# A change to a kernel

A Trainium2 kernel in raw Bass for eight cores. Each change is traced through the code before it is run; then its result is given, and at the end why.

## The inputs

From the reference program:

~~~python
kernel_name = 'mk_seq_postln_d1_jaxref_2048_bd54ba'
def setup_inputs(seed: int = 0):
    np.random.seed(seed)
    _w = jnp.asarray
    def _L0_attn_setup():
        import jax, jax.numpy as jnp
        import numpy as np
        B, T, D = (4, 2048, 2048)
        HS, NH, NG = (128, 16, 4)
        R = NH // NG
        key = jax.random.key(seed)
        ks = jax.random.split(key, 8)
        s = 0.02
        return {'x': jax.random.normal(ks[0], (B, T, D), dtype=jnp.float32), 'WQ': jax.random.normal(ks[1], (HS * NH, D), dtype=jnp.float32) * s, 'bQ': jax.random.normal(ks[2], (HS * NH,), dtype=jnp.float32) * s, 'WK': jax.random.normal(ks[3], (HS * NG, D), dtype=jnp.float32) * s, 'bK': jax.random.normal(ks[4], (HS * NG,), dtype=jnp.float32) * s, 'WV': jax.random.normal(ks[5], (HS * NG, D), dtype=jnp.float32) * s, 'bV': jax.random.normal(ks[6], (HS * NG,), dtype=jnp.float32) * s, 'proj': jax.random.normal(ks[7], (HS * NH, D), dtype=jnp.float32) * s}
    _L0_attn_in = _L0_attn_setup()
    def _L0_ffn_setup():
        import jax, jax.numpy as jnp
        import numpy as np
        HIDDEN = 2048
        INTER = 5632
        B, S = (2, 2048)
        def _ternary(key, shape):
            return jax.random.randint(key, shape, -1, 2).astype(jnp.float32)
        key = jax.random.key(seed)
        ks = jax.random.split(key, 7)
        x = jax.random.normal(ks[0], (B, S, HIDDEN), dtype=jnp.float32)
        gate_w = _ternary(ks[1], (INTER, HIDDEN))
        up_w = _ternary(ks[2], (INTER, HIDDEN))
        down_w = _ternary(ks[3], (HIDDEN, INTER))
        gate_s = jax.random.uniform(ks[4], (INTER,), minval=0.01, maxval=0.1, dtype=jnp.float32)
        up_s = jax.random.uniform(ks[5], (INTER,), minval=0.01, maxval=0.1, dtype=jnp.float32)
        down_s = jax.random.uniform(ks[6], (HIDDEN,), minval=0.01, maxval=0.1, dtype=jnp.float32)
        return {'x': x, 'gate_w': gate_w, 'up_w': up_w, 'down_w': down_w, 'gate_s': gate_s, 'up_s': up_s, 'down_s': down_s}
    _L0_ffn_in = _L0_ffn_setup()
    _d = {
        "L0_attn_x": _L0_attn_in["x"],
        "L0_attn_WQ": _L0_attn_in["WQ"],
        "L0_attn_bQ": _L0_attn_in["bQ"],
        "L0_attn_WK": _L0_attn_in["WK"],
        "L0_attn_bK": _L0_attn_in["bK"],
        "L0_attn_WV": _L0_attn_in["WV"],
        "L0_attn_bV": _L0_attn_in["bV"],
        "L0_attn_proj": _L0_attn_in["proj"],
        "L0_ffn_gate_w": _L0_ffn_in["gate_w"],
        "L0_ffn_up_w": _L0_ffn_in["up_w"],
        "L0_ffn_down_w": _L0_ffn_in["down_w"],
        "L0_ffn_gate_s": _L0_ffn_in["gate_s"],
        "L0_ffn_up_s": _L0_ffn_in["up_s"],
        "L0_ffn_down_s": _L0_ffn_in["down_s"],
    }
    _x0 = _d["L0_attn_x"]
    _d["L0_attn_x"] = jax.random.normal(jax.random.fold_in(jax.random.key(seed), 1), (2, 4096, 2048), dtype=_x0.dtype)
    del _x0
    return _d
~~~

## The kernel

This version passes the check below. Parts that the changes do not touch are left out, as marked.

~~~python
import math
import numpy as np
import ml_dtypes
import concourse.bass as bass
import concourse.mybir as mybir
from concourse.bass_utils import run_bass_kernel_spmd
F32 = mybir.dt.float32
BF16 = mybir.dt.bfloat16
AF = mybir.ActivationFunctionType
OP = mybir.AluOpType
AX = mybir.AxisListType
D = 2048
CT = 16
DQ = 512
T = 4096
NQ = 1024
NT = 8
IT = 44
EPS = 1e-5
RSQ = math.sqrt(128.0)
NEG = -1.0e30
BASE = 16512
KB = 1024
class Prog:
    def __init__(self, nc):
        self.nc = nc
        self.sems = {}
        self.cnt = {}
        self.q = {"sync": [], "gpsimd": [], "scalar": [], "tensor": [], "vector": []}
        self.own = {"tensor": "pe", "vector": "ve", "scalar": "se", "gpsimd": "ge"}
    def sem(self, name):
        if name not in self.sems:
            self.sems[name] = self.nc.alloc_semaphore(name)
            self.cnt[name] = 0
        return name
    def op(self, eng, fn, waits=(), inc=True):
        name = self.sem(self.own[eng]) if inc else None
        self.q[eng].append((fn, [w for w in waits if w is not None], name, 1))
        if not inc:
            return None
        self.cnt[name] += 1
        return (name, self.cnt[name])
    def pe(self, fn, waits=(), inc=False):
        return self.op("tensor", fn, waits, inc)
    def ve(self, fn, waits=(), inc=True):
        return self.op("vector", fn, waits, inc)
    def se(self, fn, waits=(), inc=True):
        return self.op("scalar", fn, waits, inc)
    def dma(self, eng, fn, sem, waits=()):
        name = self.sem(sem)
        self.q[eng].append((fn, [w for w in waits if w is not None], name, 16))
        self.cnt[name] += 16
        return (name, self.cnt[name])
    def wait(self, eng, waits):
        self.q[eng].append((None, [w for w in waits if w is not None], None, 0))
    def emit(self):
        with self.nc.Block() as blk:
            for eng, items in self.q.items():
                def body(e, items=items):
                    seen = {}
                    for fn, waits, name, k in items:
                        for s, v in waits:
                            if seen.get(s, 0) < v:
                                e.wait_ge(self.sems[s], v)
                                seen[s] = v
                        if fn is not None:
                            ins = fn(e)
                            if name is not None:
                                ins.then_inc(self.sems[name], k)
# ... lines 70 to 72 left out
def build_program():
    nc = bass.Bass("TRN2", target_bir_lowering=False)
    def din(name, shape, dt=F32):
        return nc.dram_tensor(name, shape, dt, kind="ExternalInput").ap()
    xT = din("xT", [NT, 128, CT, 512])
    xq = din("xq", [NT, 128, D])
    wkd = din("wkd", [128, CT, DQ])
    wvd = din("wvd", [128, CT, DQ])
    wqd = din("wqd", [CT, 128, 4, DQ])
    prd = din("prd", [4, 4, 128, 4, 512])
# ... lines 83 to 93 left out
    outd = nc.dram_tensor("outd", [NQ, D], F32, kind="ExternalOutput").ap()
    x1fd = nc.dram_tensor("x1fd", [NQ, D], F32, kind="Internal").ap()
    out_r = outd.rearrange("(q p) o -> q p o", p=128)
    x1f_r = x1fd.rearrange("(q p) o -> q p o", p=128)
    x1f_c = x1fd.rearrange("(q p) o -> p q o", p=128)
    def sb(name, shape, dt, kb):
        return nc.alloc_sbuf_tensor_at(name, [128] + shape, dt, offset=BASE + int(kb * KB))
    KV = [80, 88, 96, 104, 112, 120, 24, 16]
    kT = [sb("kT%d" % j, [4, 512], BF16, KV[j]) for j in range(NT)]
    vv = [sb("vv%d" % j, [4, 512], BF16, KV[j] + 4) for j in range(NT)]
    wk = sb("wk", [CT, DQ], BF16, 0)
    wv = sb("wv", [CT, DQ], BF16, 64)
    wqs = sb("wqs", [CT, DQ], BF16, 152)
    xown = sb("xown", [CT, 512], BF16, 16)
    xown4 = sb("xown4", [CT, 128], BF16, 192)
    xch = [sb("xch0", [CT, 512], BF16, 32), sb("xch1", [CT, 512], BF16, 48)]
    stg = [sb("stg%d" % i, [4, 512], F32, 168 + 8 * i) for i in range(3)]
    pjs = sb("pjs", [4, D], BF16, 128)
    qT = sb("qT", [4, NQ], BF16, 144)
    qn = [sb("qn0", [DQ], BF16, 205), sb("qn1", [DQ], BF16, 196)]
    LSC = [sb("lsc0", [4, 512], F32, 32), sb("lsc1", [3, 512], F32, 40)]
    LPP = [sb("lpp0", [4, 512], BF16, 184), sb("lpp1", [3, 512], BF16, 188)]
    LZN = sb("lzn", [512], BF16, 46)
    USC = sb("usc_", [8, 512], F32, 152)
    UPP = sb("upp", [8, 512], BF16, 184)
    UZN = sb("uzn", [512], BF16, 78)
    x1b = sb("x1b", [D], BF16, 74)
    y1 = [sb("y10", [D], F32, 168), sb("y11", [D], F32, 176)]
    pt = [sb("pt%d" % i, [4, 128], BF16, 192 + i) for i in range(4)]
    zT = [sb("zT%d" % i, [4, 128], BF16, 196 + i) for i in range(4)]
    x1T = [sb("x1T0", [CT, 512], BF16, 0), sb("x1T1", [CT, 512], BF16, 16)]
    gu = [sb("gu%d" % i, [2, CT, 128], BF16, 32 + 8 * i) for i in range(4)]
# ... lines 126 to 130 left out
    dsb = [sb("dsb0", [512], F32, 200), sb("dsb1", [512], F32, 202)]
    bvb = sb("bvb", [DQ], F32, 200)
    bqb = sb("bqb", [DQ], F32, 202)
    msk = sb("msk", [512], BF16, 204)
    o = 206.0
    def small(name, shape, dt=F32, size=4):
        nonlocal o
        t = sb(name, shape, dt, o)
        o += -(-math.prod(shape) * size // 32) * 32 / KB
        return t
# ... lines 141 to 149 left out
    rec = small("rec", [NT])
    st = small("st", [2, 4, 6])
    mv = small("mv", [2, 2])
    ve_ = small("vpe", [2])
    lnv = small("lnv", [2])
    rstd = small("rstd", [2])
# ... lines 156 to 159 left out
    bank = [nc.alloc_psum_tensor("pb%d" % i, [128, 512], F32) for i in range(8)]
    bankb = [b[:].bitcast(BF16) for b in bank]
    P = Prog(nc)
    bf = [None] * 8
    t_wk, t_wv = [None] * CT, [None] * CT
    t_x = [[None] * CT for _ in range(NT)]
    def load_piece(dst, src, lo, hi, sem, table, waits=()):
        tk = P.dma("gpsimd", lambda e: e.dma_start(out=dst[:, lo:hi, :], in_=src[:, lo:hi, :]),
                   sem, waits)
        for ct in range(lo, hi):
            table[ct] = tk
    def load_x(j, waits):
        for p in range(4):
            load_piece(xch[j % 2], xT[j], 4 * p, 4 * p + 4, "x%d_%d" % (j % 2, p), t_x[j],
                       waits if p == 0 else ())
    cuts0 = [0, 1, 2, 4, 6, 8, 10, 12, 14, 16]
    for p, (lo, hi) in enumerate(zip(cuts0, cuts0[1:])):
        load_piece(wk, wkd, lo, hi, "wk%d" % p, t_wk)
        load_piece(xch[0], xT[0], lo, hi, "xa%d" % p, t_x[0])
        load_piece(wv, wvd, lo, hi, "wv%d" % p, t_wv)
    load_x(1, [t_x[0][10]])
    t_c = {}
    def const(nm, dst, src, waits=()):
        t_c[nm] = P.dma("sync", lambda e: e.dma_start(out=dst, in_=src), "c_" + nm, waits)
    const("bkc", bkc[:], bkd)
    const("bq16", bq16[:], bqd, [t_x[0][4]])
    for nm, dst, src in (("idb", idb[:], idbd), ("msk", msk[:], mskd), ("gsc", gsc[:], gsd),
                         ("usc", usc[:], usd), ("bvb", bvb[:], bvr.broadcast_to([128, DQ]))):
        const(nm, dst, src)
    const("bqr", stg[0][:], bqr.unsqueeze(0).broadcast_to([128, 4, DQ]), [t_x[1][15]])
    t_bqc = P.ve(lambda e: e.tensor_reduce(bqc[:], bq16[:], axis=AX.X, op=OP.add), [t_c["bq16"]])
    t_stg = [None, None, None]
    t_wq, t_pj = [None] * CT, [None] * 16
    fold_q = []
    def stage(src, table, i, dst, b, gate=None):
        tl = P.dma("sync", lambda e: e.dma_start(out=stg[b][:], in_=src), "stg%d" % b,
                   [t_stg[b], gate])
        fold_q.append((b, tl, table, i, dst))
    def fold():
        b, tl, table, i, dst = fold_q.pop(0)
        t1 = P.ve(lambda e: e.tensor_add(stg[b][:, 0:2, :], stg[b][:, 0:2, :], stg[b][:, 2:4, :]),
                  [tl])
        t_stg[b] = table[i] = P.ve(
            lambda e: e.tensor_add(dst, stg[b][:, 0, :], stg[b][:, 1, :]), [t1])
    n_wq = n_pj = 0
    def stage_wq(gate=None):
        nonlocal n_wq
        i = n_wq
        n_wq += 1
        stage(wqd[i], t_wq, i, wqs[:, i, :], (i + 1) % 3, gate)
    def stage_pj():
        nonlocal n_pj
        i = n_pj
        n_pj += 1
        g, c = i // 4, i % 4
        stage(prd[g, c], t_pj, i, pjs[:, g, c * 512:(c + 1) * 512], i % 2)
    def folds_wq(n):
        for _ in range(n):
            fold()
            if n_wq < CT:
                stage_wq()
    def folds_pj(n):
        for _ in range(n):
            fold()
            if n_pj < 16:
                stage_pj()
    t_kT = [[None] * 4 for _ in range(NT)]
    t_vv = [None] * 32
    t_own = [None] * 5
    t_qT = [None] * NT
    t_kv = [None] * NT
    def evac_k(j, dq, bk, tm):
        t_kT[j][dq] = bf[bk] = P.se(lambda e: e.activation(
            out=kT[j][:, dq, :], in_=bank[bk][:], func=AF.Identity,
            bias=bkc[:, dq:dq + 1]), [tm, t_c["bkc"]])
    def evac_v(j, sv, bk, tm):
        t_vv[j * 4 + sv] = bf[bk] = P.ve(lambda e: e.tensor_add(
            vv[j][:, sv, :], bank[bk][:], bvb[:]), [tm, t_c["bvb"]])
    def mm_k(j, dq, ct, bk, waits, inc):
        return P.pe(lambda e: e.matmul(
            bank[bk][:], wk[:, ct, dq * 128:(dq + 1) * 128], xch[j % 2][:, ct, :],
            start=(ct == 0), stop=(ct == CT - 1)), waits, inc)
    def mm_v(j, sv, ct, bk, waits, inc):
        return P.pe(lambda e: e.matmul(
            bank[bk][:], xch[j % 2][:, ct, sv * 128:(sv + 1) * 128], wv[:, ct, :],
            start=(ct == 0), stop=(ct == CT - 1)), waits, inc)
    def k_group(j, dq, bk):
        for ct in range(CT):
            tm = mm_k(j, dq, ct, bk, [t_x[j][ct], bf[bk] if ct == 0 else None], ct == CT - 1)
        evac_k(j, dq, bk, tm)
    def v_group(j, sv, bk):
        for ct in range(CT):
            tm = mm_v(j, sv, ct, bk, [t_wv[ct], bf[bk] if ct == 0 else None], ct == CT - 1)
        evac_v(j, sv, bk, tm)
        t_kv[j] = tm
    def k_outer(j):
        for ct in range(CT):
            for dq in range(4):
                tm = mm_k(j, dq, ct, dq, [t_x[j][ct], bf[dq] if ct == 0 else None], ct == CT - 1)
                if ct == CT - 1:
                    evac_k(j, dq, dq, tm)
    def own_copy(j):
        dst = xown[:, :, j * 128:(j + 1) * 128] if j < 4 else xown4[:]
        t_own[j] = P.ve(lambda e: e.tensor_copy(dst, xch[j % 2][:, :, 0:128]),
                        [t_x[j][ct] for ct in range(CT)])
    def kv_first():
        for ct in range(CT):
            last = ct == CT - 1
            for dq in range(4):
                tm = mm_k(0, dq, ct, dq, [t_wk[ct], t_x[0][ct]], last)
                if last:
                    evac_k(0, dq, dq, tm)
            for sv in range(4):
                tm = mm_v(0, sv, ct, 4 + sv, [t_wv[ct]], last)
                if last:
                    evac_v(0, sv, 4 + sv, tm)
        t_kv[0] = tm
        own_copy(0)
    def q_batch():
        for ct in range(CT):
            for dq in range(4):
                tm = P.pe(lambda e, ct=ct, dq=dq: e.matmul(
                    bank[dq][:], wqs[:, ct, dq * 128:(dq + 1) * 128], xown[:, ct, :],
                    start=(ct == 0), stop=(ct == CT - 1)),
                    [t_wq[ct], t_own[3], bf[dq]] if ct == 0 else [t_wq[ct]], ct == CT - 1)
                if ct == CT - 1:
                    t_qT[0] = bf[dq] = P.se(lambda e, dq=dq: e.activation(
                        out=qT[:, dq, 0:512], in_=bank[dq][:], func=AF.Identity,
                        bias=bqc[:, dq:dq + 1]), [tm, t_bqc])
        for i in range(1, 4):
            t_qT[i] = t_qT[0]
    t_qn = [None] * NT
    t_bqb = None
    def q_tile(i, bk):
        src = xown4[:] if i == 4 else xch[i % 2][:, :, 0:128]
        for ct in range(CT):
            tm = P.pe(lambda e, ct=ct: e.matmul(
                bank[bk][:], src[:, ct, :], wqs[:, ct, :],
                start=(ct == 0), stop=(ct == CT - 1)),
                [bf[bk], t_wq[CT - 1], t_own[4]] if ct == 0 else (), ct == CT - 1)
        if i > 4:
            t_kv[i] = tm
        t_qn[i] = bf[bk] = P.ve(lambda e: e.tensor_add(qn[i % 2][:], bank[bk][:], bqb[:]),
                                [tm, t_bqb, t_qT[i - 2]])
    def q_turn(i, bk):
        for dq in range(4):
            tm = P.pe(lambda e, dq=dq: e.transpose(
                bankb[bk][:, dq * 128:(dq + 1) * 128], qn[i % 2][:, dq * 128:(dq + 1) * 128],
                idb[:]), [bf[bk], t_qn[i], t_c["idb"]] if dq == 0 else (), dq == 3)
        t_qT[i] = bf[bk] = P.se(lambda e: e.activation(
            out=qT[:, :, i * 128:(i + 1) * 128],
            in_=bankb[bk][:, 0:512].rearrange("p (d t) -> p d t", d=4), func=AF.Copy), [tm])
    kv_first()
    stage_wq(t_x[1][15])
    stage_wq()
    for j in range(1, 7):
        load_x(j + 1, [t_kv[j - 1], t_own[j - 1] if j - 1 <= 4 else None])
        if j == 1:
            k_outer(j)
        else:
            for dq in range(4):
                k_group(j, dq, dq)
                if j == 6 and dq == 0:
                    q_turn(5, 6)
                    q_turn(4, 7)
        for sv in range(4):
            v_group(j, sv, 4 + sv)
        if j <= 4:
            own_copy(j)
        if j == 1:
            t = P.ve(lambda e: e.tensor_add(stg[0][:, 0:2, :], stg[0][:, 0:2, :], stg[0][:, 2:4, :]),
                     [t_c["bqr"]])
            t_bqb = t_stg[0] = P.ve(
                lambda e: e.tensor_add(bqb[:], stg[0][:, 0, :], stg[0][:, 1, :]), [t])
            stage_wq()
        if j < 5:
            folds_wq([0, 3, 4, 4, 5][j])
        if j == 4:
            stage_pj()
            stage_pj()
        if j == 5:
            q_batch()
            q_tile(5, 4)
            q_tile(4, 5)
            folds_pj(4)
        if j == 6:
            folds_pj(4)
    order = [3, 2, 1, 0, 7, 6, 5, 4]
    place = {i: m for m, i in enumerate(order)}
    S_BANKS, T_BANKS, Z_BANK, PJ_BANKS = [2, 3], [4, 5], 6, [7, 6]
    ns = nt = npj = npt = 0
    t_sc = {}
    t_pp = {}
    t_zn_free = None
    t_pt = [None] * 4
    t_zT = [None] * 4
    t_zTr = [None] * NT
    t_exp = [None] * NT
    t_z = [None] * NT
    t_zn = [None] * NT
    t_x1b = [None] * NT
    t_xb_free = None
    t_st1 = [None] * NT
    t_xq = [None] * NT
    t_x1T = [None] * NT
    t_stat = [None] * NT
    t_norm = [None] * NT
    t_n = [None] * NT
    def sc_of(i):
        return (USC, "u") if i > 3 else (LSC[(3 - i) % 2], (3 - i) % 2)
    def pp_of(i):
        return (UPP, "u") if i > 3 else (LPP[(3 - i) % 2], (3 - i) % 2)
    def load_xq(m):
        i = order[m]
        t_xq[i] = P.dma("sync", lambda e: e.dma_start(out=y1[m % 2][:], in_=xq[i]), "xq%d" % (m % 2),
                        [t_st1[order[m - 2]], t_x1b[order[m - 2]]] if m >= 2 else t_stg[0:2])
    def scores(i):
        nonlocal ns
        b = place[i] % 2
        buf, key = sc_of(i)
        for c in range(i, -1, -1):
            bk = S_BANKS[ns % 2]
            ns += 1
            for dq in range(4):
                tm = P.pe(lambda e, c=c, dq=dq, bk=bk: e.matmul(
                    bank[bk][:], qT[:, dq, i * 128:(i + 1) * 128], kT[c][:, dq, :],
                    start=(dq == 0), stop=(dq == 3 and c < i)),
                    [bf[bk], t_qT[i], t_kT[c][3]] if dq == 0 else (), dq == 3 and c < i)
            if c == i:
                tm = P.pe(lambda e, bk=bk: e.matmul(
                    bank[bk][:], idb[:], msk[:], start=False, stop=True), [t_c["msk"], t_c["idb"]], True)
            tv = bf[bk] = P.ve(lambda e, c=c, bk=bk: e.tensor_scalar(
                out=buf[:, i - c, :], in0=bank[bk][:], scalar1=1.0, scalar2=None,
                op0=OP.mult, op1=OP.max, accum_out=mx[:, b, c:c + 1]), [tm, t_sc.get(key)])
        tn = P.ve(lambda e: e.tensor_reduce(
            nmx[:, i:i + 1], mx[:, b, 0:i + 1], axis=AX.X, op=OP.max, negate=True), [tv])
        pb, pkey = pp_of(i)
        n = i + 1
        cuts = [(0, (n + 1) // 2, 0), ((n + 1) // 2, n, 1)] if n > 2 else [(0, n, 0)]
        te = []
        for lo, hi, h in cuts:
            te.append(P.se(lambda e, lo=lo, hi=hi, h=h: e.activation(
                out=pb[:, lo:hi, :], in_=buf[:, lo:hi, :], func=AF.Exp,
                bias=nmx[:, i:i + 1], scale=1.0, accum_out=sm[:, i, h:h + 1]), [tn, t_pp.get(pkey)]))
        t_sc[key] = te[-1]
        t_exp[i] = [te[0] if p < cuts[0][1] else te[-1] for p in range(n)]
    def turn_p(i, c):
        nonlocal nt, npt
        pb, pkey = pp_of(i)
        bk = T_BANKS[nt % 2]
        nt += 1
        r = npt % 4
        npt += 1
        for j in range(4):
            tm = P.pe(lambda e, j=j: e.transpose(
                bankb[bk][:, j * 128:(j + 1) * 128], pb[:, i - c, j * 128:(j + 1) * 128], idb[:]),
                [bf[bk], t_exp[i][i - c]] if j == 0 else (), j == 3)
        t_pp[pkey] = tm
        tv = bf[bk] = P.se(lambda e: e.activation(
            out=pt[r][:].rearrange("p j t -> p (j t)"), in_=bankb[bk][:, 0:512], func=AF.Copy),
            [tm, t_pt[r]])
        return r, tv
    def values(i, hooks=None):
        hooks = hooks or {}
        cs = list(range(i, -1, -1))
        ready = {}
        for m in range(len(cs) + 2):
            if m < len(cs):
                ready[m] = turn_p(i, cs[m])
            if m >= 2:
                c = cs[m - 2]
                r, tv = ready[m - 2]
                for j in range(4):
                    first, last = m == 2 and j == 0, m == len(cs) + 1 and j == 3
                    tm = P.pe(lambda e, c=c, r=r, j=j, first=first, last=last: e.matmul(
                        bank[Z_BANK][:], pt[r][:, j, :], vv[c][:, j, :],
                        start=first, stop=last),
                        [tv, t_vv[c * 4 + 3], bf[Z_BANK] if first else None] if j == 0 else (), j == 3)
                t_pt[r] = tm
            if m in hooks:
                hooks[m]()
        t_z[i] = tm
        zn = UZN if i > 3 else LZN
        t_zn[i] = bf[Z_BANK] = P.ve(lambda e: e.tensor_copy(zn[:], bank[Z_BANK][:]),
                                    [tm, t_zn_free])
    def turn_z(i):
        nonlocal nt, t_zn_free
        zn = UZN if i > 3 else LZN
        bk = T_BANKS[nt % 2]
        nt += 1
        for d in range(4):
            tm = P.pe(lambda e, d=d: e.transpose(
                bankb[bk][:, d * 128:(d + 1) * 128], zn[:, d * 128:(d + 1) * 128], idb[:]),
                [bf[bk], t_zn[i]] if d == 0 else (), d == 3)
        t_zn_free = tm
        t_zTr[i] = bf[bk] = P.ve(lambda e: e.tensor_copy(
            zT[i % 4][:].rearrange("p d t -> p (d t)"), bankb[bk][:, 0:512]), [tm, t_zT[i % 4]])
    def project(i):
        nonlocal npj
        b = place[i] % 2
        if i > 1:
            t1 = P.ve(lambda e: e.tensor_scalar(
                out=rec[:, i:i + 1], in0=sm[:, i, 0:1], scalar1=sm[:, i, 1:2], scalar2=RSQ,
                op0=OP.add, op1=OP.mult), [t_exp[i][-1]])
        else:
            t1 = P.ve(lambda e: e.tensor_scalar(
                out=rec[:, i:i + 1], in0=sm[:, i, 0:1], scalar1=RSQ, scalar2=None,
                op0=OP.mult), [t_exp[i][-1]])
        t_rec = P.ve(lambda e: e.reciprocal(rec[:, i:i + 1], rec[:, i:i + 1]), [t1])
        for c in range(4):
            pb = PJ_BANKS[npj % 2]
            npj += 1
            for d in range(4):
                tm = P.pe(lambda e, c=c, d=d, pb=pb: e.matmul(
                    bank[pb][:], zT[i % 4][:, d, :], pjs[:, d, c * 512:(c + 1) * 512],
                    start=(d == 0), stop=(d == 3)),
                    [bf[pb], t_zTr[i], t_pj[15]] if d == 0 else (), d == 3)
            ty = bf[pb] = P.ve(lambda e, c=c, pb=pb: e.scalar_tensor_tensor(
                out=y1[b][:, c * 512:(c + 1) * 512], in0=bank[pb][:], scalar=rec[:, i:i + 1],
                in1=y1[b][:, c * 512:(c + 1) * 512], op0=OP.mult, op1=OP.add),
                [tm, t_rec, t_xq[i]])
            ts = P.ve(lambda e, c=c: e.bn_stats(out=st[:, b, c, :], in_=y1[b][:, c * 512:(c + 1) * 512]),
                      [ty])
        t_zT[i % 4] = tm
        t1 = P.ve(lambda e: e.bn_aggr(out=mv[:, b, :], in_=st[:, b].rearrange("p a s -> p (a s)")), [ts])
        t_stat[i] = P.ve(lambda e: e.tensor_scalar(
            out=ve_[:, b:b + 1], in0=mv[:, b, 1:2], scalar1=float(EPS), scalar2=None, op0=OP.add), [t1])
    def norm_a(i):
        b = place[i] % 2
        t1 = P.se(lambda e: e.activation(out=lnv[:, b:b + 1], in_=ve_[:, b:b + 1], func=AF.Ln), [t_stat[i]])
        t1 = P.se(lambda e: e.activation(out=rstd[:, b:b + 1], in_=lnv[:, b:b + 1], func=AF.Exp,
                                         scale=-0.5), [t1])
        t_n[i] = P.ve(lambda e: e.tensor_scalar(
            out=y1[b][:], in0=y1[b][:], scalar1=mv[:, b, 0:1], scalar2=rstd[:, b:b + 1],
            op0=OP.subtract, op1=OP.mult), [t1])
        t_st1[i] = P.dma("sync", lambda e: e.dma_start(out=x1f_r[i], in_=y1[b][:]), "x1f%d" % b, [t_n[i]])
    def norm_b(i):
        m, b = place[i], place[i] % 2
        t_x1b[i] = P.se(lambda e: e.activation(out=x1b[:], in_=y1[b][:], func=AF.Copy),
                        [t_n[i], t_xb_free])
        if m + 2 < NT:
            load_xq(m + 2)
    def turn_x1(i):
        nonlocal nt, t_xb_free
        for h in range(2):
            bk = T_BANKS[nt % 2]
            nt += 1
            for d in range(8):
                tm = P.pe(lambda e, d=d, h=h, bk=bk: e.transpose(
                    bankb[bk][:, d * 128:(d + 1) * 128],
                    x1b[:, (h * 8 + d) * 128:(h * 8 + d + 1) * 128], idb[:]),
                    [bf[bk], t_x1b[i]] if d == 0 else (), d == 7)
            src = bankb[bk].rearrange("p (d t) -> p d t", d=8)
            dst = x1T[i // 4][:, h * 8:h * 8 + 8, (i % 4) * 128:(i % 4 + 1) * 128]
            if h == 0:
                ta = bf[bk] = P.se(lambda e, dst=dst, src=src: e.activation(
                    out=dst, in_=src, func=AF.Copy), [tm])
            else:
                tb = bf[bk] = P.ve(lambda e, dst=dst, src=src: e.tensor_copy(dst, src), [tm])
        t_xb_free = tm
        t_x1T[i] = [ta, tb]
# ... lines 521 to 527 left out
    def load_gu(it, waits=()):
        nonlocal ngu
        s = ngu % 4
        ngu += 1
        gu_at[it] = (s, P.dma("gpsimd", lambda e: e.dma_start(out=gu[s][:], in_=gud[it]),
                              "gu%d" % s, list(waits) + [t_gu_free[s]]))
    def half(it, tch, w, bk, more=()):
        s, tg = gu_at[it]
        xw = [t for i in range(4 * tch, 4 * tch + 4) for t in t_x1T[i]]
        for ct in range(CT):
            tm = P.pe(lambda e, ct=ct: e.matmul(
                bank[bk][:], gu[s][:, w, ct, :], x1T[tch][:, ct, :],
                start=(ct == 0), stop=(ct == CT - 1)),
                [tg, bf[bk]] + xw if ct == 0 else (), ct == CT - 1)
        t_gu_free[s] = tm
        return tm
    def unit(it, tch, gb, ub, more=(), between=None):
        nonlocal nu
        s = nu % 2
        nu += 1
        tm = half(it, tch, 0, gb)
        ta = bf[gb] = P.se(lambda e: e.activation(
            out=sil[s][:], in_=bank[gb][:], func=AF.Silu, scale=gsc[:, it:it + 1]),
            [tm, t_sil[s], t_c["gsc"], *more])
        if between is not None:
            between()
        tm = half(it, tch, 1, ub)
        t_h[it][tch] = bf[ub] = t_sil[s] = P.ve(lambda e: e.scalar_tensor_tensor(
            out=hT[tch][:, it, :], in0=bank[ub][:], scalar=usc[:, it:it + 1],
            in1=sil[s][:], op0=OP.mult, op1=OP.mult), [tm, ta, t_c["usc"], *more])
    q_tile(6, 7)
    k_group(7, 0, 0)
    folds_pj(1)
    q_turn(6, 5)
    scores(3)
    k_group(7, 1, 1)
    folds_pj(1)
    k_group(7, 2, 0)
    values(3)
    folds_pj(1)
    scores(2)
    turn_z(3)
    k_group(7, 3, 1)
    folds_pj(1)
    q_tile(7, 7)
    values(2)
    scores(1)
    turn_z(2)
    q_turn(7, 5)
    v_group(7, 0, 0)
    folds_pj(1)
    values(1)
    scores(0)
    turn_z(1)
    v_group(7, 1, 1)
    folds_pj(1)
    v_group(7, 2, 0)
    folds_pj(1)
    values(0)
    v_group(7, 3, 1)
    folds_pj(1)
    turn_z(0)
    load_xq(0)
    load_xq(1)
    FIRST = 6
    for it in range(4):
        load_gu(it, [t_z[0], t_zn_free, t_kv[7]] if it == 0 else ())
    u_more = [t_vv[31], t_qn[7]]
    scores(7)
    project(3)
    values(7, {4: lambda: norm_a(3), 7: lambda: norm_b(3)})
    project(2)
    scores(6)
    turn_x1(3)
    turn_z(7)
    values(6, {3: lambda: norm_a(2), 6: lambda: norm_b(2)})
    project(1)
    scores(5)
    turn_x1(2)
    turn_z(6)
    values(5, {3: lambda: norm_a(1), 5: lambda: norm_b(1)})
    project(0)
    scores(4)
    turn_x1(1)
    turn_z(5)
    values(4, {3: lambda: norm_a(0), 5: lambda: norm_b(0)})
    project(7)
    turn_x1(0)
    turn_z(4)
    unit(0, 0, 0, 1, u_more, lambda: (norm_a(7), norm_b(7)))
    load_gu(4)
    project(6)
    unit(1, 0, 0, 1, u_more, lambda: (norm_a(6),))
    load_gu(5)
    turn_x1(7)
    norm_b(6)
    project(5)
    unit(2, 0, 0, 1, u_more, lambda: (norm_a(5),))
    turn_x1(6)
    norm_b(5)
    project(4)
    unit(3, 0, 0, 1, u_more, lambda: (norm_a(4),))
    turn_x1(5)
    norm_b(4)
    unit(4, 0, 0, 1, u_more)
    unit(5, 0, 0, 1, u_more)
    turn_x1(4)
    att_end = [w for i in range(NT) for w in t_x1T[i]] + [t_st1[4], t_st1[5]]
    ring = [0, 1, 2, 3, 4, 5, 6, 7]
    nr = 0
    seq = [(2, 1), (3, 1), (4, 1), (5, 1)]
    again = [0, 1]
    for it in range(FIRST, IT):
        seq += [(it, 1), (it, 0)]
        if it in (12, 20):
            seq.append(((it - 12) // 8, 1))
    loads = [s[0] for n, s in enumerate(seq) if n >= 4 and s[1] == 1]
    t_dT = [None] * 44
    t_dT_free = [None] * 44
    def load_dT(s, waits):
        t_dT[s] = P.dma("gpsimd", lambda e: e.dma_start(out=dT[s % 8][:], in_=dnd[s // 11, s % 11]),
                        "dT%d" % (s % 8), waits)
    left = {}
    for it, h in seq:
        left[it] = left.get(it, 0) + 1
    for n, (it, h) in enumerate(seq):
# ... lines 654 to 674 left out
        def mm(tt, it, waits, inc):
            s = ch * 11 + it // 4
            return P.pe(lambda e: e.matmul(
                bank[tt][:], hT[tt // 4][:, it, (tt % 4) * 128:(tt % 4 + 1) * 128], dT[s % 8][:, it % 4, :],
                start=(it == 0), stop=(it == IT - 1)), waits, inc)
        cut = 40 if ch < 3 else 12
        tm = None
        for it in range(cut):
# ... lines 683 to 736 left out
    for ch in range(4):
        down(ch)
    P.wait("sync", [t_out[-1]])
    P.emit()
    return nc
def rows(c):
    b, cc = c // 4, c % 4
    return b, (np.arange(NT)[:, None] * 512 + cc * 128 + np.arange(128)[None, :]).reshape(-1)
# ... lines 745 to 748 left out
    def arr(a):
        return np.asarray(a, f32)
    def con(a):
        return np.ascontiguousarray(a)
# ... lines 753 to 756 left out
    wqd = con(WQ.reshape(4, DQ, CT, 128).transpose(2, 3, 0, 1))
    prd = con(proj.reshape(4, 4, 128, 4, 512).transpose(1, 3, 2, 0, 4))
# ... lines 759 to 792 left out
~~~

## The check

Each version is built for the chip and then run in the instruction-level simulator with its race detector on. The run must end, and the outputs must be finite and agree with the reference within bounds. A version can fail by a data race, a semaphore race, a deadlock, NaN or inf, wrong values, a read of memory that it has not written, or a refusal by the build. The simulator fills memory that was never written with NaN and refuses most reads of bytes that still belong to an earlier tile.

## Change 1, to the kernel above

~~~diff
--- before.py
+++ after.py
@@ -105,12 +105,12 @@
     wv = sb("wv", [CT, DQ], BF16, 64)
     wqs = sb("wqs", [CT, DQ], BF16, 152)
     xown = sb("xown", [CT, 512], BF16, 16)
-    xown4 = sb("xown4", [CT, 128], BF16, 192)
+    xown4 = [sb("xown4", [CT, 128], BF16, 192), sb("xown5", [CT, 128], BF16, 196)]
     xch = [sb("xch0", [CT, 512], BF16, 32), sb("xch1", [CT, 512], BF16, 48)]
     stg = [sb("stg%d" % i, [4, 512], F32, 168 + 8 * i) for i in range(3)]
     pjs = sb("pjs", [4, D], BF16, 128)
     qT = sb("qT", [4, NQ], BF16, 144)
-    qn = [sb("qn0", [DQ], BF16, 205), sb("qn1", [DQ], BF16, 196)]
+    qn = sb("qn", [DQ], BF16, 205)
     LSC = [sb("lsc0", [4, 512], F32, 32), sb("lsc1", [3, 512], F32, 40)]
     LPP = [sb("lpp0", [4, 512], BF16, 184), sb("lpp1", [3, 512], BF16, 188)]
     LZN = sb("lzn", [512], BF16, 46)
@@ -118,7 +118,7 @@
     UPP = sb("upp", [8, 512], BF16, 184)
     UZN = sb("uzn", [512], BF16, 78)
     x1b = sb("x1b", [D], BF16, 74)
-    y1 = [sb("y10", [D], F32, 168), sb("y11", [D], F32, 176)]
+    y1 = [sb("y1%d" % i, [D], F32, kb) for i, kb in enumerate((168, 176, 152, 160))]
     pt = [sb("pt%d" % i, [4, 128], BF16, 192 + i) for i in range(4)]
     zT = [sb("zT%d" % i, [4, 128], BF16, 196 + i) for i in range(4)]
     x1T = [sb("x1T0", [CT, 512], BF16, 0), sb("x1T1", [CT, 512], BF16, 16)]
@@ -177,7 +177,7 @@
         load_piece(wk, wkd, lo, hi, "wk%d" % p, t_wk)
         load_piece(xch[0], xT[0], lo, hi, "xa%d" % p, t_x[0])
         load_piece(wv, wvd, lo, hi, "wv%d" % p, t_wv)
-    load_x(1, [t_x[0][10]])
+    load_x(1, [t_x[0][12]])
     t_c = {}
     def const(nm, dst, src, waits=()):
         t_c[nm] = P.dma("sync", lambda e: e.dma_start(out=dst, in_=src), "c_" + nm, waits)
@@ -201,31 +201,34 @@
                   [tl])
         t_stg[b] = table[i] = P.ve(
             lambda e: e.tensor_add(dst, stg[b][:, 0, :], stg[b][:, 1, :]), [t1])
+        return b
     n_wq = n_pj = 0
-    def stage_wq(gate=None):
+    def stage_wq(b, gate=None):
         nonlocal n_wq
         i = n_wq
         n_wq += 1
-        stage(wqd[i], t_wq, i, wqs[:, i, :], (i + 1) % 3, gate)
-    def stage_pj():
+        stage(wqd[i], t_wq, i, wqs[:, i, :], b, gate)
+    def stage_pj(b):
         nonlocal n_pj
         i = n_pj
         n_pj += 1
         g, c = i // 4, i % 4
-        stage(prd[g, c], t_pj, i, pjs[:, g, c * 512:(c + 1) * 512], i % 2)
+        stage(prd[g, c], t_pj, i, pjs[:, g, c * 512:(c + 1) * 512], b)
     def folds_wq(n):
         for _ in range(n):
-            fold()
+            b = fold()
             if n_wq < CT:
-                stage_wq()
+                stage_wq(b)
+            else:
+                stage_pj(b)
     def folds_pj(n):
         for _ in range(n):
-            fold()
-            if n_pj < 16:
-                stage_pj()
+            b = fold()
+            if n_pj < 16 and not (b == 2 and n_pj >= 9):
+                stage_pj(b)
     t_kT = [[None] * 4 for _ in range(NT)]
     t_vv = [None] * 32
-    t_own = [None] * 5
+    t_own = [None] * 6
     t_qT = [None] * NT
     t_kv = [None] * NT
     def evac_k(j, dq, bk, tm):
@@ -259,7 +262,7 @@
                 if ct == CT - 1:
                     evac_k(j, dq, dq, tm)
     def own_copy(j):
-        dst = xown[:, :, j * 128:(j + 1) * 128] if j < 4 else xown4[:]
+        dst = xown[:, :, j * 128:(j + 1) * 128] if j < 4 else xown4[j - 4][:]
         t_own[j] = P.ve(lambda e: e.tensor_copy(dst, xch[j % 2][:, :, 0:128]),
                         [t_x[j][ct] for ct in range(CT)])
     def kv_first():
@@ -289,31 +292,34 @@
         for i in range(1, 4):
             t_qT[i] = t_qT[0]
     t_qn = [None] * NT
+    t_qn_free = None
     t_bqb = None
     def q_tile(i, bk):
-        src = xown4[:] if i == 4 else xch[i % 2][:, :, 0:128]
+        src = xown4[i - 4][:] if i < 6 else xch[i % 2][:, :, 0:128]
         for ct in range(CT):
             tm = P.pe(lambda e, ct=ct: e.matmul(
                 bank[bk][:], src[:, ct, :], wqs[:, ct, :],
                 start=(ct == 0), stop=(ct == CT - 1)),
-                [bf[bk], t_wq[CT - 1], t_own[4]] if ct == 0 else (), ct == CT - 1)
-        if i > 4:
+                [bf[bk], t_wq[CT - 1], t_own[5]] if ct == 0 else (), ct == CT - 1)
+        if i > 5:
             t_kv[i] = tm
-        t_qn[i] = bf[bk] = P.ve(lambda e: e.tensor_add(qn[i % 2][:], bank[bk][:], bqb[:]),
-                                [tm, t_bqb, t_qT[i - 2]])
+        t_qn[i] = bf[bk] = P.ve(lambda e: e.tensor_add(qn[:], bank[bk][:], bqb[:]),
+                                [tm, t_bqb, t_qn_free])
     def q_turn(i, bk):
+        nonlocal t_qn_free
         for dq in range(4):
             tm = P.pe(lambda e, dq=dq: e.transpose(
-                bankb[bk][:, dq * 128:(dq + 1) * 128], qn[i % 2][:, dq * 128:(dq + 1) * 128],
+                bankb[bk][:, dq * 128:(dq + 1) * 128], qn[:, dq * 128:(dq + 1) * 128],
                 idb[:]), [bf[bk], t_qn[i], t_c["idb"]] if dq == 0 else (), dq == 3)
+        t_qn_free = tm
         t_qT[i] = bf[bk] = P.se(lambda e: e.activation(
             out=qT[:, :, i * 128:(i + 1) * 128],
             in_=bankb[bk][:, 0:512].rearrange("p (d t) -> p d t", d=4), func=AF.Copy), [tm])
     kv_first()
-    stage_wq(t_x[1][15])
-    stage_wq()
+    stage_wq(1, t_x[1][15])
+    stage_wq(2)
     for j in range(1, 7):
-        load_x(j + 1, [t_kv[j - 1], t_own[j - 1] if j - 1 <= 4 else None])
+        load_x(j + 1, [t_kv[j - 1], t_own[j - 1]])
         if j == 1:
             k_outer(j)
         else:
@@ -321,33 +327,34 @@
                 k_group(j, dq, dq)
                 if j == 6 and dq == 0:
                     q_turn(5, 6)
+                    q_tile(4, 4)
+                if j == 6 and dq == 1:
                     q_turn(4, 7)
+        if j == 6:
+            folds_pj(2)
         for sv in range(4):
             v_group(j, sv, 4 + sv)
-        if j <= 4:
+        if j <= 5:
             own_copy(j)
         if j == 1:
             t = P.ve(lambda e: e.tensor_add(stg[0][:, 0:2, :], stg[0][:, 0:2, :], stg[0][:, 2:4, :]),
                      [t_c["bqr"]])
             t_bqb = t_stg[0] = P.ve(
                 lambda e: e.tensor_add(bqb[:], stg[0][:, 0, :], stg[0][:, 1, :]), [t])
-            stage_wq()
+            stage_wq(0)
         if j < 5:
             folds_wq([0, 3, 4, 4, 5][j])
-        if j == 4:
-            stage_pj()
-            stage_pj()
         if j == 5:
+            folds_pj(3)
             q_batch()
-            q_tile(5, 4)
-            q_tile(4, 5)
-            folds_pj(4)
+            q_tile(5, 5)
+            folds_pj(3)
         if j == 6:
-            folds_pj(4)
+            folds_pj(2)
     order = [3, 2, 1, 0, 7, 6, 5, 4]
     place = {i: m for m, i in enumerate(order)}
-    S_BANKS, T_BANKS, Z_BANK, PJ_BANKS = [2, 3], [4, 5], 6, [7, 6]
-    ns = nt = npj = npt = 0
+    S_BANKS, T_BANKS, Z_BANK = [2, 3], [4, 5, 7], 6
+    ns = nt = npt = 0
     t_sc = {}
     t_pp = {}
     t_zn_free = None
@@ -355,6 +362,7 @@
     t_zT = [None] * 4
     t_zTr = [None] * NT
     t_exp = [None] * NT
+    t_nm = [None] * NT
     t_z = [None] * NT
     t_zn = [None] * NT
     t_x1b = [None] * NT
@@ -363,16 +371,19 @@
     t_xq = [None] * NT
     t_x1T = [None] * NT
     t_stat = [None] * NT
+    t_rec = [None] * NT
     t_norm = [None] * NT
     t_n = [None] * NT
     def sc_of(i):
         return (USC, "u") if i > 3 else (LSC[(3 - i) % 2], (3 - i) % 2)
     def pp_of(i):
         return (UPP, "u") if i > 3 else (LPP[(3 - i) % 2], (3 - i) % 2)
+    buf1 = [0, 1, 0, 1, 0, 1, 2, 3]
     def load_xq(m):
-        i = order[m]
-        t_xq[i] = P.dma("sync", lambda e: e.dma_start(out=y1[m % 2][:], in_=xq[i]), "xq%d" % (m % 2),
-                        [t_st1[order[m - 2]], t_x1b[order[m - 2]]] if m >= 2 else t_stg[0:2])
+        i, b = order[m], buf1[m]
+        w = [t_st1[order[m - 2]], t_x1b[order[m - 2]]] if 2 <= m < 6 else ([t_stg[b]] if m < 2 else [t_exp[4][-1]])
+        t_xq[i] = P.dma("sync", lambda e: e.dma_start(out=y1[b][:], in_=xq[i]), "xq%d" % b,
+                        [t for t in w if t is not None])
     def scores(i):
         nonlocal ns
         b = place[i] % 2
@@ -393,7 +404,11 @@
                 op0=OP.mult, op1=OP.max, accum_out=mx[:, b, c:c + 1]), [tm, t_sc.get(key)])
         tn = P.ve(lambda e: e.tensor_reduce(
             nmx[:, i:i + 1], mx[:, b, 0:i + 1], axis=AX.X, op=OP.max, negate=True), [tv])
+        t_nm[i] = tn
+    def softmax(i):
+        buf, key = sc_of(i)
         pb, pkey = pp_of(i)
+        tn = t_nm[i]
         n = i + 1
         cuts = [(0, (n + 1) // 2, 0), ((n + 1) // 2, n, 1)] if n > 2 else [(0, n, 0)]
         te = []
@@ -406,7 +421,7 @@
     def turn_p(i, c):
         nonlocal nt, npt
         pb, pkey = pp_of(i)
-        bk = T_BANKS[nt % 2]
+        bk = T_BANKS[nt % 3]
         nt += 1
         r = npt % 4
         npt += 1
@@ -445,7 +460,7 @@
     def turn_z(i):
         nonlocal nt, t_zn_free
         zn = UZN if i > 3 else LZN
-        bk = T_BANKS[nt % 2]
+        bk = T_BANKS[nt % 3]
         nt += 1
         for d in range(4):
             tm = P.pe(lambda e, d=d: e.transpose(
@@ -454,9 +469,7 @@
         t_zn_free = tm
         t_zTr[i] = bf[bk] = P.ve(lambda e: e.tensor_copy(
             zT[i % 4][:].rearrange("p d t -> p (d t)"), bankb[bk][:, 0:512]), [tm, t_zT[i % 4]])
-    def project(i):
-        nonlocal npj
-        b = place[i] % 2
+    def reciprocal(i):
         if i > 1:
             t1 = P.ve(lambda e: e.tensor_scalar(
                 out=rec[:, i:i + 1], in0=sm[:, i, 0:1], scalar1=sm[:, i, 1:2], scalar2=RSQ,
@@ -465,44 +478,48 @@
             t1 = P.ve(lambda e: e.tensor_scalar(
                 out=rec[:, i:i + 1], in0=sm[:, i, 0:1], scalar1=RSQ, scalar2=None,
                 op0=OP.mult), [t_exp[i][-1]])
-        t_rec = P.ve(lambda e: e.reciprocal(rec[:, i:i + 1], rec[:, i:i + 1]), [t1])
-        for c in range(4):
-            pb = PJ_BANKS[npj % 2]
-            npj += 1
-            for d in range(4):
-                tm = P.pe(lambda e, c=c, d=d, pb=pb: e.matmul(
-                    bank[pb][:], zT[i % 4][:, d, :], pjs[:, d, c * 512:(c + 1) * 512],
-                    start=(d == 0), stop=(d == 3)),
-                    [bf[pb], t_zTr[i], t_pj[15]] if d == 0 else (), d == 3)
-            ty = bf[pb] = P.ve(lambda e, c=c, pb=pb: e.scalar_tensor_tensor(
-                out=y1[b][:, c * 512:(c + 1) * 512], in0=bank[pb][:], scalar=rec[:, i:i + 1],
-                in1=y1[b][:, c * 512:(c + 1) * 512], op0=OP.mult, op1=OP.add),
-                [tm, t_rec, t_xq[i]])
-            ts = P.ve(lambda e, c=c: e.bn_stats(out=st[:, b, c, :], in_=y1[b][:, c * 512:(c + 1) * 512]),
-                      [ty])
+        t_rec[i] = P.ve(lambda e: e.reciprocal(rec[:, i:i + 1], rec[:, i:i + 1]), [t1])
+    def project(i, c, pb):
+        b, h = buf1[place[i]], place[i] % 2
+        if c == 0:
+            reciprocal(i)
+        for d in range(4):
+            tm = P.pe(lambda e, d=d: e.matmul(
+                bank[pb][:], zT[i % 4][:, d, :], pjs[:, d, c * 512:(c + 1) * 512],
+                start=(d == 0), stop=(d == 3)),
+                [bf[pb], t_zTr[i], t_pj[15]] if d == 0 else (), d == 3)
+        ty = bf[pb] = P.ve(lambda e: e.scalar_tensor_tensor(
+            out=y1[b][:, c * 512:(c + 1) * 512], in0=bank[pb][:], scalar=rec[:, i:i + 1],
+            in1=y1[b][:, c * 512:(c + 1) * 512], op0=OP.mult, op1=OP.add),
+            [tm, t_rec[i], t_xq[i]])
+        ts = P.ve(lambda e: e.bn_stats(out=st[:, h, c, :], in_=y1[b][:, c * 512:(c + 1) * 512]),
+                  [ty])
         t_zT[i % 4] = tm
-        t1 = P.ve(lambda e: e.bn_aggr(out=mv[:, b, :], in_=st[:, b].rearrange("p a s -> p (a s)")), [ts])
-        t_stat[i] = P.ve(lambda e: e.tensor_scalar(
-            out=ve_[:, b:b + 1], in0=mv[:, b, 1:2], scalar1=float(EPS), scalar2=None, op0=OP.add), [t1])
+        if c == 3:
+            t1 = P.ve(lambda e: e.bn_aggr(out=mv[:, h, :], in_=st[:, h].rearrange("p a s -> p (a s)")),
+                      [ts])
+            t_stat[i] = P.ve(lambda e: e.tensor_scalar(
+                out=ve_[:, h:h + 1], in0=mv[:, h, 1:2], scalar1=float(EPS), scalar2=None, op0=OP.add),
+                [t1])
     def norm_a(i):
-        b = place[i] % 2
-        t1 = P.se(lambda e: e.activation(out=lnv[:, b:b + 1], in_=ve_[:, b:b + 1], func=AF.Ln), [t_stat[i]])
-        t1 = P.se(lambda e: e.activation(out=rstd[:, b:b + 1], in_=lnv[:, b:b + 1], func=AF.Exp,
+        b, h = buf1[place[i]], place[i] % 2
+        t1 = P.se(lambda e: e.activation(out=lnv[:, h:h + 1], in_=ve_[:, h:h + 1], func=AF.Ln), [t_stat[i]])
+        t1 = P.se(lambda e: e.activation(out=rstd[:, h:h + 1], in_=lnv[:, h:h + 1], func=AF.Exp,
                                          scale=-0.5), [t1])
         t_n[i] = P.ve(lambda e: e.tensor_scalar(
-            out=y1[b][:], in0=y1[b][:], scalar1=mv[:, b, 0:1], scalar2=rstd[:, b:b + 1],
+            out=y1[b][:], in0=y1[b][:], scalar1=mv[:, h, 0:1], scalar2=rstd[:, h:h + 1],
             op0=OP.subtract, op1=OP.mult), [t1])
         t_st1[i] = P.dma("sync", lambda e: e.dma_start(out=x1f_r[i], in_=y1[b][:]), "x1f%d" % b, [t_n[i]])
     def norm_b(i):
-        m, b = place[i], place[i] % 2
+        m, b = place[i], buf1[place[i]]
         t_x1b[i] = P.se(lambda e: e.activation(out=x1b[:], in_=y1[b][:], func=AF.Copy),
                         [t_n[i], t_xb_free])
-        if m + 2 < NT:
+        if m + 2 < 6:
             load_xq(m + 2)
     def turn_x1(i):
         nonlocal nt, t_xb_free
         for h in range(2):
-            bk = T_BANKS[nt % 2]
+            bk = T_BANKS[nt % 3]
             nt += 1
             for d in range(8):
                 tm = P.pe(lambda e, d=d, h=h, bk=bk: e.transpose(
@@ -541,7 +558,7 @@
                 [tg, bf[bk]] + xw if ct == 0 else (), ct == CT - 1)
         t_gu_free[s] = tm
         return tm
-    def unit(it, tch, gb, ub, more=(), between=None):
+    def unit(it, tch, gb, ub, more=(), between=()):
         nonlocal nu
         s = nu % 2
         nu += 1
@@ -549,90 +566,94 @@
         ta = bf[gb] = P.se(lambda e: e.activation(
             out=sil[s][:], in_=bank[gb][:], func=AF.Silu, scale=gsc[:, it:it + 1]),
             [tm, t_sil[s], t_c["gsc"], *more])
-        if between is not None:
-            between()
+        for fn in between:
+            fn()
         tm = half(it, tch, 1, ub)
         t_h[it][tch] = bf[ub] = t_sil[s] = P.ve(lambda e: e.scalar_tensor_tensor(
             out=hT[tch][:, it, :], in0=bank[ub][:], scalar=usc[:, it:it + 1],
             in1=sil[s][:], op0=OP.mult, op1=OP.mult), [tm, ta, t_c["usc"], *more])
-    q_tile(6, 7)
+    q_tile(6, 1)
     k_group(7, 0, 0)
-    folds_pj(1)
     q_turn(6, 5)
     scores(3)
+    softmax(3)
+    folds_pj(2)
     k_group(7, 1, 1)
-    folds_pj(1)
     k_group(7, 2, 0)
     values(3)
+    scores(2)
+    softmax(2)
     folds_pj(1)
-    scores(2)
     turn_z(3)
     k_group(7, 3, 1)
-    folds_pj(1)
-    q_tile(7, 7)
+    q_tile(7, 0)
     values(2)
     scores(1)
+    softmax(1)
+    folds_pj(1)
     turn_z(2)
     q_turn(7, 5)
-    v_group(7, 0, 0)
-    folds_pj(1)
+    v_group(7, 0, 1)
     values(1)
     scores(0)
+    softmax(0)
+    folds_pj(1)
     turn_z(1)
-    v_group(7, 1, 1)
+    v_group(7, 1, 0)
     folds_pj(1)
-    v_group(7, 2, 0)
-    folds_pj(1)
-    values(0)
-    v_group(7, 3, 1)
-    folds_pj(1)
-    turn_z(0)
+    v_group(7, 2, 1)
     load_xq(0)
     load_xq(1)
+    values(0)
+    v_group(7, 3, 0)
+    turn_z(0)
     FIRST = 6
     for it in range(4):
         load_gu(it, [t_z[0], t_zn_free, t_kv[7]] if it == 0 else ())
     u_more = [t_vv[31], t_qn[7]]
-    scores(7)
-    project(3)
-    values(7, {4: lambda: norm_a(3), 7: lambda: norm_b(3)})
-    project(2)
-    scores(6)
-    turn_x1(3)
-    turn_z(7)
-    values(6, {3: lambda: norm_a(2), 6: lambda: norm_b(2)})
-    project(1)
-    scores(5)
-    turn_x1(2)
-    turn_z(6)
-    values(5, {3: lambda: norm_a(1), 5: lambda: norm_b(1)})
-    project(0)
-    scores(4)
-    turn_x1(1)
-    turn_z(5)
-    values(4, {3: lambda: norm_a(0), 5: lambda: norm_b(0)})
-    project(7)
+    def part(i, c, pb):
+        return lambda: project(i, c, pb)
+    prev = None
+    for i, lo in ((7, 3), (6, 2), (5, 1), (4, 0)):
+        scores(i)
+        if prev is not None:
+            turn_x1(lo + 1)
+        softmax(i)
+        if prev is not None:
+            turn_z(prev)
+        project(lo, 0, 0)
+        project(lo, 1, 1)
+        values(i, {1: part(lo, 2, 0), 2: part(lo, 3, 1), i - 1: lambda lo=lo: norm_a(lo),
+                   i + 1: lambda lo=lo: norm_b(lo)})
+        prev = i
+    load_xq(6)
+    load_xq(7)
+    project(7, 0, 0)
+    project(7, 1, 1)
     turn_x1(0)
+    project(7, 2, 7)
+    project(7, 3, 6)
     turn_z(4)
-    unit(0, 0, 0, 1, u_more, lambda: (norm_a(7), norm_b(7)))
+    unit(0, 0, 0, 1, u_more, [lambda: norm_a(7)])
+    norm_b(7)
     load_gu(4)
-    project(6)
-    unit(1, 0, 0, 1, u_more, lambda: (norm_a(6),))
+    project(6, 0, 7)
+    project(6, 1, 6)
+    unit(1, 0, 0, 1, u_more, [part(6, 2, 7), part(6, 3, 6), lambda: turn_x1(7), lambda: norm_a(6)])
+    norm_b(6)
     load_gu(5)
-    turn_x1(7)
-    norm_b(6)
-    project(5)
-    unit(2, 0, 0, 1, u_more, lambda: (norm_a(5),))
-    turn_x1(6)
+    project(5, 0, 7)
+    project(5, 1, 6)
+    unit(2, 0, 0, 1, u_more, [part(5, 2, 7), part(5, 3, 6), lambda: turn_x1(6), lambda: norm_a(5)])
     norm_b(5)
-    project(4)
-    unit(3, 0, 0, 1, u_more, lambda: (norm_a(4),))
-    turn_x1(5)
+    project(4, 0, 7)
+    project(4, 1, 6)
+    unit(3, 0, 0, 1, u_more, [part(4, 2, 7), part(4, 3, 6), lambda: turn_x1(5), lambda: norm_a(4)])
     norm_b(4)
     unit(4, 0, 0, 1, u_more)
+    turn_x1(4)
     unit(5, 0, 0, 1, u_more)
-    turn_x1(4)
-    att_end = [w for i in range(NT) for w in t_x1T[i]] + [t_st1[4], t_st1[5]]
+    att_end = [w for i in range(NT) for w in t_x1T[i]] + [t_st1[i] for i in (7, 6, 5, 4)]
     ring = [0, 1, 2, 3, 4, 5, 6, 7]
     nr = 0
     seq = [(2, 1), (3, 1), (4, 1), (5, 1)]
~~~

### Trace

1. The diff in order.
 - `xown4` becomes two buffers, at 192 and 196; `qn` becomes one, at 205; `y1` becomes four, at 168, 176, 152, 160.
 - The gate of `load_x(1)` moves to `t_x[0][12]`.
 - `fold` returns its buffer, and the `stage_wq`/`stage_pj` chain reuses it.
 - `t_own` has 6 entries; `own_copy(5)` is new; `q_tile(5)` reads `xown4[1]`; `q_tile(4)` moves into j = 6.
 - `t_qn_free` is new.
 - T_BANKS gains bank 7; PJ_BANKS goes.
 - `load_xq` uses `buf1`; `scores` is split from `softmax`; `project` is cut into four parts.
 - The tail is reordered, `between` becomes a list, and `att_end` takes four stores.

2. Can the new order deadlock? `P.op` appends in program order and every wait is a token already returned by an earlier call, so no cycle can form. The danger is a token still None or stale when its list is built. The later steps look for that.

3. Staging by hand. Queue at start: w0 on b1, w1 on b2, then w2 on b0. `folds_wq` runs 3+4+4+5 = 16 folds. The first 13 stage w3..w15. Folds of w13 (b2), w14 (b0), w15 (b1) stage pj0, pj1, pj2. At j = 5, three folds stage pj3 (b2), pj4 (b0), pj5 (b1); three more stage pj6, pj7, pj8, giving `n_pj` = 9. At j = 6, folding pj6 (b2) with `n_pj` 9 stages nothing. pj7 stages pj9 on b0, pj8 stages pj10 on b1, pj9 stages pj11 on b0. The tail's folds number 2+1+1+1+1 = 6 and take pj10..pj15. All 16 are folded and the queue ends empty.

4. Does stg2 (184..192) still receive a DMA when LPP is written? Its last load is pj6, folded on VectorE before `scores(3)`. `softmax(3)` waits `t_nm[3]`, a later VectorE tick. No load to b2 follows. LPP0 and LPP1 are safe.

5. `load_xq(0)` and `load_xq(1)` wait `[t_stg[b]]`. When they are called, after `v_group(7, 2, 1)`, the sixth tail fold is emitted, so `t_stg[0]` is pj15's and `t_stg[1]` is pj14's. These are the last users of 168..184.

6. x buffers. Old `q_tile(5)` read xch1 and set `t_kv[5]`. Now it reads xown5, written by `own_copy(5)`, and waits `t_own[5]`. `load_x(7, [t_kv[5], t_own[5]])` is built at j = 6, after `own_copy(5)`, so the overwrite waits for both the PE and VectorE readers. The same wait keeps the `x1_p` increments behind the VectorE waits. `q_tile(4)` waits `t_own[5]`, a later tick than `t_own[4]`. `q_tile(6)` reads xch0, still x6, because no load follows into it; `q_tile(7)` comes after `k_group(7, 0, 0)` waited on every piece of x7.

7. Single `qn`. The sequence is tile 5, turn 5, tile 4, turn 4, tile 6, turn 6, tile 7, turn 7. Each tile's add waits `t_qn_free`, the PE token of the preceding turn; the first sees None with no earlier reader. Every turn waits `t_qn[i]`. Banks: tile 5 on 5, turn 5 on 6, tile 4 on 4, turn 4 on 7, all through `bf`; tile 6 on 1, tile 7 on 0.

8. Overlays at 192..200. pt is written by ScalarE after a PE transpose that follows `q_tile(4)`; zT is written by VectorE after `turn_z`'s transposes, which follow `q_tile(5)`. The Trainium skill's page "TensorE: Matmul & The Clock Gate" says matmuls complete in program order, so the waited token covers the earlier reads.

9. Could `scores(7)` overwrite wqs while `q_tile(7)` reads it? USC's VectorE write waits a later PE token, so the reads are done. LSC0 at 32 likewise follows all readers of xch0.

10. y1[2] and y1[3] at 152..168 lie over USC. `load_xq(6)` and `load_xq(7)` are called after the loop and wait `t_exp[4][-1]`, the second exp of tile 4, reading slots 3..4; the first exp precedes it in ScalarE's semaphore count. No later scores write occurs. m = 2..5 are issued from `norm_b(3)`, (2), (1), (0), waiting for the store and x1b copy of the previous tile in that buffer. `norm_b(7)` has m = 4, so it loads nothing twice. The unit buffers `sil` and `hT` are in lines left out; their placement against 152..168 cannot be checked.

11. Split scores and softmax. For i = 6, scores write USC waiting `t_sc["u"]`, set by `softmax(7)` one trip earlier. `scores(1)` uses LSC0 and waits `softmax(3)`; `scores(0)` uses LSC1 and waits `softmax(2)`. `nmx` has a column per tile and `t_nm[i]` is kept, so `turn_x1` in between is harmless.

12. Hooks. i = 7: keys 1, 2, 6, 8 within m = 0..9. i = 4: keys 1, 2, 3, 5 within 0..6. No collision; `lo` is bound. Parts 2 and 3 use banks 0 and 1 while group Z holds bank 6, so no open group is cleared.

13. zT reuse: `turn_z(7)` writes zT[3] waiting `t_zT[3]`, already set by `project(3, 3, 1)` in `values(7)`. Tiles 6, 5 and 4 follow the same pattern, with `turn_z(4)` after project(0). UZN: `turn_z(7)` is emitted before `values(6)`, giving a current `t_zn_free`. x1b: `turn_x1(3)` precedes `norm_b(2)`, and `turn_x1(7)`, (6), (5) each precede the next `norm_b`.

14. Bank 7 now serves transposes and project parts; bank 6 serves Z and then parts. Every user waits `bf[bk]` and replaces it with its evacuation, so no engine pair meets in a bank. Three T banks with four pt slots: slot r returns at m + 4, while its matmuls were emitted at m + 2, so `t_pt[r]` is current.

15. Statistics. `st`, `mv` and `ve_` use h = place % 2. Tile 5 reuses h = 0 after `norm_a(7)`; `t_n[7]` on VectorE waits the ScalarE read of `ve_`, so the new write is ordered. `bn_aggr` waits `ts` of part 3, whose tick covers parts 0..2.

16. Semaphores `xq2`, `xq3`, `x1f2`, `x1f3` carry one DMA each. x1f0 carries tiles 3, 1, 7, of which 3 and 1 are each gated by the next load; x1f1 carries 2, 0, 6. `att_end` lists 7, 6, 5, 4, covering all eight stores. `down` is partly left out, so its use of x1f cannot be traced.

17. `load_gu(0)` waits `t_z[0]`, `t_zn_free`, `t_kv[7]`. All are from `values(0)`, `turn_z(0)` and `v_group(7, 3, 0)`, covering LSC, LZN and xch1. Unit 0 follows `turn_x1(0)`, so its x1T tokens exist.

18. Weighing: no unordered access appears in the printed lines. The riskiest new access is the load into y1[2]/y1[3] over USC, closed by `[t_exp[4][-1]]`. The remaining doubt is in the omitted placements and in `down`. The forecast is a pass.

Verdict before the run: it passes the check (chance of passing: 86 in 100).

### Result

The version passed the check. It also gave the right result on a Trainium2 chip.

## Why change 1 passed

A near version failed with a data race:

~~~text
RaceCondition: Single-core race (core 0)
WRITE(stg0_67) without proper synchronization with prior op WRITE(stg0_67) that updates stg0 to 128, but this WRITE only waited on stg0 >= 112. Both are SDMA packets (numbered per (queue, engine) ring, over the whole run, in the order their producers registered them): prior is packets on HWDGE queue of SP (qSPDynamicHW) engines 0,1,2,3,4,5,6,7,8,9,10,11,12,13,14,15 (#31 on engine 0); current is packets on HWDGE queue of SP (qSPDynamicHW) engines 0,1,2,3,4,5,6,7,8,9,10,11,12,13,14,15 (#33 on engine 0): same ring (engine 0), but no packet from #31 up to (not including) #33 carries DMB or WB, and [cut]
[cut]
~~~

From that version to this one:

~~~diff
--- before.py
+++ after.py
@@ -202,28 +202,29 @@
         t_stg[b] = table[i] = P.ve(
             lambda e: e.tensor_add(dst, stg[b][:, 0, :], stg[b][:, 1, :]), [t1])
+        return b
     n_wq = n_pj = 0
-    def stage_wq(gate=None):
+    def stage_wq(b, gate=None):
         nonlocal n_wq
         i = n_wq
         n_wq += 1
-        stage(wqd[i], t_wq, i, wqs[:, i, :], (i + 1) % 3, gate)
-    def stage_pj():
+        stage(wqd[i], t_wq, i, wqs[:, i, :], b, gate)
+    def stage_pj(b):
         nonlocal n_pj
         i = n_pj
         n_pj += 1
         g, c = i // 4, i % 4
-        stage(prd[g, c], t_pj, i, pjs[:, g, c * 512:(c + 1) * 512], (i + 2) % 3 if i < 9 else (i + 1) % 2)
+        stage(prd[g, c], t_pj, i, pjs[:, g, c * 512:(c + 1) * 512], b)
     def folds_wq(n):
         for _ in range(n):
-            fold()
+            b = fold()
             if n_wq < CT:
-                stage_wq()
+                stage_wq(b)
             else:
-                stage_pj()
+                stage_pj(b)
     def folds_pj(n):
         for _ in range(n):
-            fold()
-            if n_pj < 16:
-                stage_pj()
+            b = fold()
+            if n_pj < 16 and not (b == 2 and n_pj >= 9):
+                stage_pj(b)
     t_kT = [[None] * 4 for _ in range(NT)]
     t_vv = [None] * 32
@@ -316,6 +317,6 @@
             in_=bankb[bk][:, 0:512].rearrange("p (d t) -> p d t", d=4), func=AF.Copy), [tm])
     kv_first()
-    stage_wq(t_x[1][15])
-    stage_wq()
+    stage_wq(1, t_x[1][15])
+    stage_wq(2)
     for j in range(1, 7):
         load_x(j + 1, [t_kv[j - 1], t_own[j - 1]])
@@ -341,5 +342,5 @@
             t_bqb = t_stg[0] = P.ve(
                 lambda e: e.tensor_add(bqb[:], stg[0][:, 0, :], stg[0][:, 1, :]), [t])
-            stage_wq()
+            stage_wq(0)
         if j < 5:
             folds_wq([0, 3, 4, 4, 5][j])
~~~

The easiest place to break is the return of staging from three buffers to two. `folds_wq` ends with pj0 on buffer 2, pj1 on 0 and pj2 on 1. The six folds of j = 5 stage pj3 to pj8 on 2, 0, 1, 2, 0, 1. The next fold frees buffer 2, which this version then leaves empty; LPP lies over it and is written from `softmax(3)` on.

The near version chose the buffer by index: `(i + 2) % 3 if i < 9 else (i + 1) % 2`. Folding pj6 freed buffer 2, but it staged pj9 on buffer 0, where pj7 was still unfolded. `t_stg[0]` was then the fold of pj4.

The count fits the message. The loads on stg0 are w2, w5, w8, w11, w14, pj1, pj4, pj7: pj4 brings the semaphore to 112 and pj7 to 128. The message has a write that waited only for 112 against the one that makes 128. It does not print the load names, but the count picks them out.

Now `fold` returns `b` and `stage_pj(b)` refills that buffer, so `t_stg[b]` is the fold of its newest load. `not (b == 2 and n_pj >= 9)` retires buffer 2.

The rule that an unwaited second write races comes from the message. The Trainium skill's page "DMA: Bandwidth & Descriptors" agrees: DMAs are ordered by the completion semaphore, not by a shared queue.

The trace in hindsight. The forecast was right. Step 3 decided it: its buffer walk recounts correctly, including pj6 staging nothing, pj9 going to buffer 0 after pj7's fold, and six tail folds. It never says that `t_stg[b]` must be the fold of the buffer's newest load, which is the reason the near version shows, and step 18 ranks the load over USC as riskiest instead.

Step 14 is false in "Every user waits `bf[bk]`": in `kv_first`, `mm_v` on bank 7 gets only `[t_wv[ct]]`. That is the bank's first use, so nothing is lost.

Steps 10, 16 and 18 left `sil`, `hT` and `down` open, as lines left out. The result settles that no fault arose there in the simulator, and the chip run gave the right result.

To carry over. When staging loads move from a ring of three buffers to two, list load and fold per buffer across the switch, and check that each new load waits for the fold of the newest earlier load in that same buffer.
